# A change to a kernel

A Trainium2 kernel in Tile. Each change is traced through the code before it is run; then its result is given, and at the end why.

## The inputs

From the reference program:

~~~python
kernel_name = 'mk_conv_attn_hybrid_d2_conv_nchw256_76ff1d'
~~~

The reference program's inputs, by name, type and shape:

~~~text
x: float32 [2, 256, 56, 56]
L0_conv_w_qkv1: float32 [768, 256]
L0_conv_w_qkv2: float32 [768, 1, 3, 3]
L0_conv_rpb0: float32 [4, 13, 13]
L0_conv_rpb1: float32 [4, 13, 13]
L0_conv_w_proj: float32 [256, 256]
L1_attn_Wq: float32 [256, 256]
L1_attn_Wk: float32 [256, 256]
L1_attn_Wv: float32 [256, 256]
L1_attn_Wm: float32 [256, 256]
L1_attn_W1: float32 [512, 512]
L1_attn_W2: float32 [512, 256]
L1_attn_g1: float32 [256]
L1_attn_b1: float32 [256]
L1_attn_g2: float32 [256]
L1_attn_b2: float32 [256]
L1_ffn_Wr: float32 [256, 8]
L1_ffn_br: float32 [8]
L1_ffn_ln_g: float32 [8, 256]
L1_ffn_ln_b: float32 [8, 256]
L1_ffn_W1: float32 [8, 256, 1024]
L1_ffn_b1: float32 [8, 1024]
L1_ffn_W2: float32 [8, 1024, 256]
L1_ffn_b2: float32 [8, 256]
~~~

## The kernel

This version passes the check below. Parts that the changes do not touch are left out, as marked.

~~~python
from contextlib import ExitStack
import numpy as np
import concourse.bass as bass
import concourse.tile as tile
from concourse import mybir
from concourse.masks import make_identity
from concourse._compat import with_exitstack
F32 = mybir.dt.float32
AF = mybir.ActivationFunctionType
ALU = mybir.AluOpType
AX = mybir.AxisListType
PSUM = bass.MemoryType.PSUM
DRAM = bass.MemoryType.DRAM
P = 128
B, C, HH, WW = 2, 256, 56, 56
T = HH * WW
TT = 112
NT = T // TT
G = 448
NG = T // G
NH = 4
HD = 32
SCALE = HD**-0.5
NEG = -1e30
E = 8
FF = 1024
NJ = FF // P
def shape_constants():
    p = np.arange(P)
    g8 = ((p[:, None] // 8 == p[None] // 8) / 8.0).astype(np.float32)
    m32 = (p[:, None] // 32 == p[None] // 32).astype(np.float32)
    def col_mask(rows, n):
        c = np.tile(np.arange(n), rows)
        start = np.clip(c - 3, 0, n - 7)
        k = np.arange(n)[None]
        ok = (k >= start[:, None]) & (k < start[:, None] + 7)
        return np.where(ok, 0.0, NEG).astype(np.float32)
    def row_mask(rows, n):
        r = np.repeat(np.arange(rows), n)[:, None]
        j = np.arange(rows + 6)[None]
        return np.where((j >= r) & (j <= r + 6), 0.0, NEG).astype(np.float32)
    return {
        "c_g8": g8,
        "c_m32": m32,
        "c_cm0": col_mask(2, 56),
        "c_rm0": row_mask(2, 56),
        "c_cm1": col_mask(4, 28),
        "c_rm1": row_mask(4, 28),
        "c_iota": np.tile(np.arange(E, dtype=np.float32) - E, (TT, 1)),
    }
@with_exitstack
def hybrid_kernel(ctx: ExitStack, tc: tile.TileContext, a: dict, out: bass.AP):
    nc = tc.nc
    dram = ctx.enter_context(tc.tile_pool(name="dram", bufs=1, space=DRAM))
    const = ctx.enter_context(tc.tile_pool(name="const", bufs=1))
    tpool = ctx.enter_context(tc.tile_pool(name="tok", bufs=1))
    ident = const.tile([P, P], F32, name="ident")
    make_identity(nc, ident)
    mhalf = const.tile([P, 4], F32, name="mhalf")
    nc.vector.memset(mhalf, -0.5)
    t_sb = tpool.tile([TT, B * NT, C], F32, name="t_sb")
    def rstd_of(pool, var, eps, tag):
        n, m = var.shape
        r = pool.tile([n, m], F32, name=f"rs_{tag}", tag=f"rs_{tag}")
        nc.vector.tensor_scalar(r, var, eps, None, ALU.add)
        nc.gpsimd.tensor_tensor(r, r, mhalf[:n, :m], ALU.pow)
        return r
    def mean_var(pool, srcs, tag):
        n = len(srcs)
        st = pool.tile([TT, n, 6], F32, name=f"st_{tag}", tag=f"st_{tag}")
        mv = pool.tile([TT, n, 2], F32, name=f"mv_{tag}", tag=f"mv_{tag}")
        for i, s in enumerate(srcs):
            nc.vector.bn_stats(st[:, i, :], s)
            nc.vector.bn_aggr(mv[:, i, :], st[:, i, :])
        return mv
    def norm(out_, in_, mv, rstd, i):
        nc.vector.tensor_scalar(
            out_, in_, mv[:, i, 0:1], rstd[:, i : i + 1], ALU.subtract, ALU.mult
        )
    evac_n = [0]
    def evac(dst, src):
        evac_n[0] += 1
        if evac_n[0] % 2:
            nc.scalar.copy(dst, src)
        else:
            nc.vector.tensor_copy(dst, src)
    yd = [dram.tile([3 * C, T], F32, name=f"yd{b}") for b in range(B)]
    with ExitStack() as ph:
        wp = ph.enter_context(tc.tile_pool(name="p1w", bufs=1))
        xp = ph.enter_context(tc.tile_pool(name="p1x", bufs=2))
        yp = ph.enter_context(tc.tile_pool(name="p1y", bufs=2))
        cp = ph.enter_context(tc.tile_pool(name="p1c", bufs=3))
        sp = ph.enter_context(tc.tile_pool(name="p1s", bufs=2))
        ps_t = ph.enter_context(tc.tile_pool(name="p1pt", bufs=2, space=PSUM))
        ps_y = ph.enter_context(tc.tile_pool(name="p1py", bufs=3, space=PSUM))
        ps_c = ph.enter_context(tc.tile_pool(name="p1pc", bufs=2, space=PSUM))
        ps_g = ph.enter_context(tc.tile_pool(name="p1pg", bufs=1, space=PSUM))
        xv = a["x"].rearrange("b (ct p) h w -> b p ct (h w)", p=P)
        xs = []
        for b in range(B):
            x_sb = xp.tile([P, 2, T], F32, name="x_sb")
# ... lines 102 to 105 left out
        g8 = wp.tile([P, P], F32, name="g8")
        nc.sync.dma_start(g8, a["c_g8"])
        wq1 = wp.tile([P, 2, 3 * C], F32, name="wq1")
        nc.sync.dma_start(wq1, a["w_qkv1_t"].rearrange("(ct p) o -> p ct o", p=P))
        w2 = wp.tile([P, 6, 9], F32, name="w2")
# ... lines 111 to 115 left out
        for oc in on_pe:
            d = wp.tile([P, 9, P], F32, name=f"diag{oc}")
# ... lines 118 to 120 left out
        for b in range(B):
            x_sb = xs[b]
            st = sp.tile([P, 2, NG, 6], F32, name="st")
            mv = sp.tile([P, 2, 2], F32, name="mv")
# ... lines 125 to 128 left out
            gps = ps_g.tile([P, 4], F32, name="gps")
            gm = sp.tile([P, 2], F32, name="gm")
            nc.tensor.matmul(gps[:, 0:2], g8, mv[:, :, 0], start=True, stop=True)
            nc.vector.tensor_copy(gm, gps[:, 0:2])
            dv = sp.tile([P, 2], F32, name="dv")
# ... lines 134 to 138 left out
            for i in range(NT // 2):
                tp = ps_t.tile([TT, 2, C], F32, name="tp")
# ... lines 141 to 154 left out
            for oc in range(6):
                ypad = yp.tile([P, HH + 2, WW + 2], F32, name="ypad")
# ... lines 157 to 164 left out
                for g in range(NG):
                    py = ps_y.tile([P, G], F32, name="py")
# ... lines 167 to 178 left out
                for hf in range(2):
                    r0 = hf * HH // 2
                    yc = cp.tile([P, HH // 2, WW], F32, name="yc")
                    if oc in on_pe:
                        for g0, rows in ((0, 8), (8, 8), (16, 8), (24, 4)):
                            pc = ps_c.tile([P, 8, WW], F32, name="pc")
# ... lines 185 to 208 left out
    with ExitStack() as ph:
        bp = ph.enter_context(tc.tile_pool(name="p2b", bufs=1))
        kvp = ph.enter_context(tc.tile_pool(name="p2kv", bufs=2))
        op = ph.enter_context(tc.tile_pool(name="p2o", bufs=1))
        ldp = ph.enter_context(tc.tile_pool(name="p2l", bufs=2))
        qp = ph.enter_context(tc.tile_pool(name="p2q", bufs=2))
        ap_ = ph.enter_context(tc.tile_pool(name="p2a", bufs=4))
        sm = ph.enter_context(tc.tile_pool(name="p2s", bufs=4))
        ps_s = ph.enter_context(tc.tile_pool(name="p2ps", bufs=2, space=PSUM))
        ps_p = ph.enter_context(tc.tile_pool(name="p2pp", bufs=2, space=PSUM))
        ps_o = ph.enter_context(tc.tile_pool(name="p2po", bufs=1, space=PSUM))
        ps_m = ph.enter_context(tc.tile_pool(name="p2pm", bufs=1, space=PSUM))
        wpr = bp.tile([P, 2, C], F32, name="wpr")
        nc.sync.dma_start(wpr, a["w_proj_t"].rearrange("(s p) o -> p s o", p=P))
        bt, bi = [], []
        for s, (rows, n, nm, shift) in enumerate(((2, 56, 12, 1), (4, 28, 10, 3))):
            pitch = n + 12
            wide = n * (pitch + 1)
            row = ldp.tile([NH * 13, 13], F32, name=f"rrow{s}", bufs=1)
            nc.sync.dma_start(row, a[f"L0_conv_rpb{s}"].rearrange("h i j -> (h i) j"))
            pad = ldp.tile([NH * 13, n, pitch + 1], F32, name=f"rpad{s}", tag="rpad", bufs=1)
# ... lines 230 to 233 left out
            rp = dram.tile([NH * 13, wide], F32, name=f"rp{s}")
            nc.sync.dma_start(rp, pad.rearrange("p c x -> p (c x)"))
            cm = bp.tile([TT, n], F32, name=f"cm{s}")
            nc.sync.dma_start(cm, a[f"c_cm{s}"])
            rm = bp.tile([TT, rows + 6], F32, name=f"rm{s}")
            nc.sync.dma_start(rm, a[f"c_rm{s}"])
            tb = bp.tile([TT, NH, nm, n], F32, name=f"bt{s}")
# ... lines 241 to 252 left out
            ti = bp.tile([TT, NH, rows + 6, n], F32, name=f"bi{s}")
# ... lines 254 to 262 left out
        def attend(qT, kT, k0, nk, bias, chunks):
            po = ps_o.tile([P, TT], F32, name="po")
            for pr in range(2):
                s_ps = ps_s.tile([TT, 2, 512], F32, name="s_ps")
# ... lines 267 to 271 left out
                s_sb = ap_.tile([TT, 2, G], F32, name="s_sb")
                sv = s_sb[:, :, :nk]
                nc.vector.tensor_tensor(sv, s_ps[:, :, :nk], bias[:, 2 * pr : 2 * pr + 2, :], ALU.add)
                nmx = sm.tile([TT, 2], F32, name="nmx")
                nc.vector.tensor_reduce(nmx, sv, AX.X, ALU.max, negate=True)
                den = sm.tile([TT, 2], F32, name="den")
# ... lines 278 to 282 left out
                rden = sm.tile([TT, 2], F32, name="rden")
# ... lines 284 to 288 left out
                for j in range(2):
                    h = 2 * pr + j
                    hs = slice(HD * h, HD * (h + 1))
                    pt = ps_p.tile([TT, 4, TT], F32, name="pt")
                    pT = ap_.tile([TT, 4, TT], F32, name="pT")
# ... lines 294 to 308 left out
        for b in range(B):
            ytok = yd[b].rearrange("c t -> (c t)").rearrange("(n f) -> n f", f=3 * C)
            ysub = ytok.rearrange("(r pi c pj) f -> pi pj r c f", pi=2, pj=2, c=28)
            oT1 = op.tile([P, T], F32, name="oT1")
            oT1v = oT1.rearrange("p (r pi c pj) -> p pi pj r c", pi=2, pj=2, c=28)
            f = P
            v1 = kvp.tile([TT, 4, 8, P], F32, name="v1", tag="v")
            kT = kvp.tile([P, 4, 784], F32, name="kT1", tag="kT", bufs=1)
            for pi in range(2):
                for pj in range(2):
                    kk = 2 * pi + pj
                    y1 = ysub[pi, pj]
                    k_ld = ldp.tile([TT, 8, P], F32, name="k_ld")
                    q_ld = ldp.tile([TT, 7, P], F32, name="q_ld")
# ... lines 323 to 329 left out
                    pm = ps_m.tile([P, G], F32, name="pm")
# ... lines 331 to 333 left out
                    pm = ps_m.tile([P, G], F32, name="pm")
# ... lines 335 to 340 left out
                    qT = qp.tile([P, 7, TT], F32, name="qT1", tag="qT")
                    for j0, j1 in ((0, 4), (4, 7)):
                        pm = ps_m.tile([P, G], F32, name="pm")
# ... lines 344 to 373 left out
            v0 = kvp.tile([TT, 29, P], F32, name="v0", tag="v")
            kT = kvp.tile([P, T], F32, name="kT0", tag="kT", bufs=1)
# ... lines 376 to 379 left out
            for g in range(NG + 1):
                pm = ps_m.tile([P, G], F32, name="pm")
                k_ld = ldp.tile([TT, 8, P], F32, name="k_ld")
# ... lines 383 to 396 left out
            for i in range(NT):
                if i % 4 == 0:
                    q_ld = ldp.tile([TT, 7, P], F32, name="q_ld")
                    nc.sync.dma_start(q_ld[:, 0:4, :], qall[:, i : i + 4, 0:P])
                    pm = ps_m.tile([P, G], F32, name="pm")
                    for j in range(4):
                        nc.tensor.transpose(pm[:, j * TT : (j + 1) * TT], q_ld[:, j, :], ident[:TT, :TT])
                    qT = qp.tile([P, 7, TT], F32, name="qT0", tag="qT")
# ... lines 405 to 419 left out
                o0 = qp.tile([P, TT], F32, name="o0")
                nc.scalar.copy(o0, po)
                pj_ = ps_m.tile([TT, C], F32, name="pj", tag="pm")
                nc.tensor.matmul(pj_, oT1[:, i * TT : (i + 1) * TT], wpr[:, 1, :], start=True, stop=False)
                nc.tensor.matmul(pj_, o0, wpr[:, 0, :], start=False, stop=True)
                ti = t_sb[:, b * NT + i, :]
                nc.vector.tensor_tensor(ti, pj_, ti, ALU.add)
    w1p = ctx.enter_context(tc.tile_pool(name="moew1", bufs=2))
    xtp = ctx.enter_context(tc.tile_pool(name="xT", bufs=1))
    w_all_p = ctx.enter_context(tc.tile_pool(name="wall", bufs=1))
    xT = [xtp.tile([P, 2, T], F32, name=f"xT{b}") for b in range(B)]
    w_all = w_all_p.tile([TT, B * NT, E], F32, name="w_all")
    def load_w1(e):
        w1e = w1p.tile([P, 2, FF], F32, name="w1e")
        nc.sync.dma_start(w1e, a["L1_ffn_W1"][e].rearrange("(ct p) f -> p ct f", p=P))
        return w1e
    w1_next = load_w1(0)
    with ExitStack() as ph:
        wp = ph.enter_context(tc.tile_pool(name="p3w", bufs=1))
        wk = ph.enter_context(tc.tile_pool(name="p3k", bufs=2))
        big = ph.enter_context(tc.tile_pool(name="p3g", bufs=1))
        sm = ph.enter_context(tc.tile_pool(name="p3s", bufs=3))
        ps_b = ph.enter_context(tc.tile_pool(name="p3pb", bufs=4, space=PSUM))
        ps_2 = ph.enter_context(tc.tile_pool(name="p3p2", bufs=2, space=PSUM))
        ps_k = ph.enter_context(tc.tile_pool(name="p3pk", bufs=1, space=PSUM))
        def load(name, src, shape):
            w = wp.tile(shape, F32, name=name)
            nc.gpsimd.dma_start(w, src)
            return w
        def rows(name, n):
            return a[name].rearrange("(k p) o -> p k o", p=P)
        wkv = wp.tile([P, 2, 2 * C], F32, name="wkv")
        nc.gpsimd.dma_start(wkv[:, :, 0:C], rows("L1_attn_Wk", 2))
        nc.gpsimd.dma_start(wkv[:, :, C : 2 * C], rows("L1_attn_Wv", 2))
        wq = load("wq", rows("L1_attn_Wq", 2), [P, 2, C])
# ... lines 455 to 457 left out
        wr = load("wr", rows("L1_ffn_Wr", 2), [P, 2, E])
        m32 = load("m32", a["c_m32"], [P, P])
        iota = load("iota", a["c_iota"], [TT, E])
        b2e = load("b2e", a["L1_ffn_b2"], [E, C])
        g1b1 = wp.tile([P, 2, 2], F32, name="g1b1")
        with nc.allow_non_contiguous_dma(reason="512 values"):
# ... lines 464 to 469 left out
        brb = load("brb", a["L1_ffn_br"].partition_broadcast(TT), [TT, E])
        def elu1(dst, src, tag):
            m = wk.tile(list(src.shape), F32, name=f"elu_{tag}", tag=f"elu_{tag}")
            nc.vector.tensor_scalar(m, src, 0.0, None, ALU.min)
            nc.scalar.activation(m, m, AF.Exp)
            nc.vector.scalar_tensor_tensor(dst, src, 0.0, m, ALU.max, ALU.add)
        def transpose_tile(pts, k, src):
            for ct in range(2):
                nc.tensor.transpose(
                    pts[ct][:, k * TT : (k + 1) * TT], src[:, ct * P : (ct + 1) * P], ident[:TT, :TT]
                )
        def bc(x, n):
            return x.unsqueeze(2).to_broadcast([x.shape[0], x.shape[1], n])
        def top_two(lg, wout):
            mx = sm.tile([TT, 4], F32, name="mx")
            p = sm.tile([TT, 4, E], F32, name="prob")
            iob = iota.unsqueeze(1).to_broadcast([TT, 4, E])
            nc.vector.tensor_tensor(p, lg, brb.unsqueeze(1).to_broadcast([TT, 4, E]), ALU.add)
            nc.vector.tensor_reduce(mx, p, AX.X, ALU.max)
            nc.vector.tensor_tensor(p, p, bc(mx, E), ALU.subtract)
            nc.scalar.activation(p, p, AF.Exp)
            ms, ohs = [], []
            for k in range(2):
                m = sm.tile([TT, 4], F32, name=f"m{k}")
                oh = sm.tile([TT, 4, E], F32, name=f"oh{k}")
                ix = sm.tile([TT, 4], F32, name=f"ix{k}")
                nc.vector.tensor_reduce(m, p, AX.X, ALU.max)
                nc.vector.tensor_tensor(oh, p, bc(m, E), ALU.is_equal)
                nc.vector.tensor_tensor(oh, oh, iob, ALU.mult)
                nc.vector.tensor_reduce(ix, oh, AX.X, ALU.min)
                nc.vector.tensor_tensor(oh, iob, bc(ix, E), ALU.is_equal)
                if k == 0:
                    nc.vector.scalar_tensor_tensor(p, oh, -4.0, p, ALU.mult, ALU.add)
                ms.append(m)
                ohs.append(oh)
            r = sm.tile([TT, 4], F32, name="rsum")
            nc.vector.tensor_tensor(r, ms[0], ms[1], ALU.add)
            nc.vector.reciprocal(r, r)
            for k in range(2):
                nc.vector.tensor_tensor(ms[k], ms[k], r, ALU.mult)
                nc.vector.tensor_tensor(ohs[k], ohs[k], bc(ms[k], E), ALU.mult)
            nc.vector.tensor_tensor(wout, ohs[0], ohs[1], ALU.add)
        for b in range(B):
            kvps = [ps_k.tile([P, P + 1], F32, name=f"kvps{hg}") for hg in range(2)]
            for g in range(NG):
                n0 = b * NT + 4 * g
                tiles = [t_sb[:, n0 + k, :] for k in range(4)]
                mv = mean_var(sm, tiles, "t")
                rs = rstd_of(sm, mv[:, :, 1], 1e-5, "t")
                xt = wk.tile([TT, 4, C], F32, name="xt")
                pts = [ps_b.tile([P, G], F32, name="pts", tag="pb") for _ in range(2)]
# ... lines 521 to 526 left out
                for ct in range(2):
                    evac(xT[b][:, ct, g * G : (g + 1) * G], pts[ct])
                for k in range(4):
                    i = 4 * g + k
                    kv = ps_b.tile([TT, 2 * C], F32, name="kv", tag="pb")
                    for ct in range(2):
                        nc.tensor.matmul(
                            kv, xT[b][:, ct, i * TT : (i + 1) * TT], wkv[:, ct, :],
                            start=(ct == 0), stop=(ct == 1),
                        )
                    ks = wk.tile([TT, C], F32, name="ks")
                    elu1(ks, kv[:, 0:C], "k")
                    vs = wk.tile([TT, 2, P + 1], F32, name="vs")
# ... lines 540 to 547 left out
            for hg in range(2):
                kvm = wk.tile([P, P], F32, name=f"kvm{hg}")
                nc.vector.scalar_tensor_tensor(kvm, kvps[hg][:, 0:P], 1.0 / T, m32, ALU.mult, ALU.mult)
                kcol = sm.tile([P, 1], F32, name=f"kcol{hg}")
                nc.vector.tensor_copy(kcol, kvps[hg][:, P : P + 1])
                ksm = wk.tile([P, P], F32, name=f"ksm{hg}")
# ... lines 554 to 556 left out
            def attend_merge(g):
                cols = slice(g * G, (g + 1) * G)
                qT = big.tile([P, 2, G], F32, name="qTl")
                msgT = big.tile([P, 2, G], F32, name="msgT")
                for oc in range(2):
                    pq = ps_b.tile([P, G], F32, name="pq", tag="pb")
                    for ct in range(2):
                        nc.tensor.matmul(
                            pq, wq[:, ct, oc * P : (oc + 1) * P], xT[b][:, ct, cols],
# ... lines 566 to 568 left out
                for hg in range(2):
                    pn = ps_b.tile([P, G], F32, name="pn", tag="pb")
                    pd = ps_b.tile([P, G], F32, name="pd", tag="pb")
                    nc.tensor.matmul(pd, ksb[hg], qT[:, hg, :], start=True, stop=True)
                    nc.tensor.matmul(pn, kvb[hg], qT[:, hg, :], start=True, stop=True)
                    z = wk.tile([P, G], F32, name="z")
# ... lines 575 to 577 left out
                pts = [ps_b.tile([P, G], F32, name="pts", tag="pb") for _ in range(2)]
                for pr in range(2):
                    pm = ps_2.tile([TT, 2, C], F32, name="pm2")
# ... lines 581 to 589 left out
                    mn = wk.tile([TT, 2, C], F32, name="mn")
# ... lines 591 to 593 left out
                m2T = big.tile([P, 2, G], F32, name="m2T", bufs=2)
# ... lines 595 to 599 left out
            def feed_forward(g, m2T):
                cols = slice(g * G, (g + 1) * G)
                n0 = b * NT + 4 * g
                hT = big.tile([P, 4, G], F32, name="hTl")
                for oc in range(4):
                    p1 = ps_b.tile([P, G], F32, name="p1", tag="pb")
                    for k in range(4):
                        rhs = xT[b][:, k, cols] if k < 2 else m2T[:, k - 2, :]
                        nc.tensor.matmul(
                            p1, fw1[:, k, oc * P : (oc + 1) * P], rhs, start=(k == 0), stop=(k == 3)
                        )
                    nc.scalar.activation(hT[:, oc, :], p1, AF.Relu)
                for pr in range(2):
                    pm = ps_2.tile([TT, 2, C], F32, name="pm2")
# ... lines 614 to 622 left out
                    mn = wk.tile([TT, 2, C], F32, name="mn")
# ... lines 624 to 627 left out
                    nc.gpsimd.tensor_tensor(mn, mn, b2.unsqueeze(1).to_broadcast([TT, 2, C]), ALU.add)
                    nc.gpsimd.tensor_tensor(tt, tt, mn, ALU.add)
            def route(g):
                cols = slice(g * G, (g + 1) * G)
                n0 = b * NT + 4 * g
                tiles = [t_sb[:, n0 + k, :] for k in range(4)]
                mv = mean_var(sm, tiles, "t")
                rs = rstd_of(sm, mv[:, :, 1], 1e-5, "t")
                xt = wk.tile([TT, 4, C], F32, name="xt")
                pts = [ps_b.tile([P, G], F32, name="pts", tag="pb") for _ in range(2)]
                for k in range(4):
                    norm(xt[:, k, :], tiles[k], mv, rs, k)
                    transpose_tile(pts, k, xt[:, k, :])
                x2T = big.tile([P, 2, G], F32, name="x2T")
                for ct in range(2):
                    evac(x2T[:, ct, :], pts[ct])
                mv = mean_var(sm, [xt[:, k, :] for k in range(4)], "t")
                rs = rstd_of(sm, mv[:, :, 1], 1e-5, "t")
                pts = [ps_b.tile([P, G], F32, name="pts", tag="pb") for _ in range(2)]
                for k in range(4):
                    norm(xt[:, k, :], xt[:, k, :], mv, rs, k)
                    transpose_tile(pts, k, xt[:, k, :])
                for ct in range(2):
                    evac(xT[b][:, ct, cols], pts[ct])
                pl = ps_2.tile([TT, 4, E], F32, name="pl", tag="pm2")
                for k in range(4):
                    for ct in range(2):
                        nc.tensor.matmul(
                            pl[:, k, :], x2T[:, ct, k * TT : (k + 1) * TT], wr[:, ct, :],
                            start=(ct == 0), stop=(ct == 1),
                        )
                wg = w_all[:, n0 : n0 + 4, :]
                top_two(pl, wg)
                pw = ps_2.tile([E, 4, TT], F32, name="pw", tag="pm2")
                for k in range(4):
                    nc.tensor.transpose(pw[:, k, :], w_all[:, n0 + k, :], ident[:TT, :TT])
                wT = sm.tile([E, 4, TT], F32, name="wT", bufs=2)
                nc.scalar.copy(wT, pw)
                for pr in range(2):
                    pm = ps_2.tile([TT, 2, C], F32, name="pm2")
                    for k in range(2):
                        nc.tensor.matmul(pm[:, k, :], wT[:, 2 * pr + k, :], b2e, start=True, stop=True)
                    tt = t_sb[:, n0 + 2 * pr : n0 + 2 * pr + 2, :]
                    nc.vector.tensor_tensor(tt, pm, tt, ALU.add)
# ... lines 672 to 679 left out
    with ExitStack() as ph:
        wp = ph.enter_context(tc.tile_pool(name="p4w", bufs=1))
        w2p = ph.enter_context(tc.tile_pool(name="p4w2", bufs=2))
        xp = ph.enter_context(tc.tile_pool(name="p4x", bufs=2))
        hp = ph.enter_context(tc.tile_pool(name="p4h", bufs=2))
        ps_h = ph.enter_context(tc.tile_pool(name="p4ph", bufs=4, space=PSUM))
        ps_y = ph.enter_context(tc.tile_pool(name="p4py", bufs=2, space=PSUM))
        ps_t = ph.enter_context(tc.tile_pool(name="p4pt", bufs=2, space=PSUM))
        lg = wp.tile([P, 2, E], F32, name="lg")
        nc.sync.dma_start(lg, a["ln_g_t"].rearrange("(ct p) e -> p ct e", p=P))
        lb = wp.tile([P, 2, E], F32, name="lb")
        nc.sync.dma_start(lb, a["ln_b_t"].rearrange("(ct p) e -> p ct e", p=P))
        b1 = wp.tile([P, NJ, E], F32, name="b1")
        nc.sync.dma_start(b1, a["b1_t"].rearrange("(j p) e -> p j e", p=P))
        ov = out.rearrange("b (ct p) h w -> b ct p (h w)", p=P)
        for e in range(E):
            w1e = w1_next
            w2e = w2p.tile([P, NJ, C], F32, name="w2e")
            nc.sync.dma_start(w2e, a["L1_ffn_W2"][e].rearrange("(j p) d -> p j d", p=P))
            if e + 1 < E:
                w1_next = load_w1(e + 1)
            for b in range(B):
                for g in range(NG):
                    n0 = b * NT + 4 * g
                    xe = xp.tile([P, 2, G], F32, name="xe")
                    for ct in range(2):
                        nc.vector.tensor_scalar(
                            xe[:, ct, :], xT[b][:, ct, g * G : (g + 1) * G],
                            lg[:, ct, e : e + 1], lb[:, ct, e : e + 1], ALU.mult, ALU.add,
                        )
                    hT = hp.tile([P, NJ, G], F32, name="hT")
                    for j in range(NJ):
                        p1 = ps_h.tile([P, G], F32, name="ph")
                        for ct in range(2):
                            nc.tensor.matmul(
                                p1, w1e[:, ct, j * P : (j + 1) * P], xe[:, ct, :],
                                start=(ct == 0), stop=(ct == 1),
                            )
                        nc.scalar.activation(hT[:, j, :], p1, AF.Gelu, bias=b1[:, j, e : e + 1])
                    for pr in range(2):
                        py = ps_y.tile([TT, 2, C], F32, name="py2")
                        for k in range(2):
                            n = 2 * pr + k
                            for j in range(NJ):
                                nc.tensor.matmul(
                                    py[:, k, :], hT[:, j, n * TT : (n + 1) * TT], w2e[:, j, :],
                                    start=(j == 0), stop=(j == NJ - 1),
                                )
                            tt = t_sb[:, n0 + n, :]
                            nc.vector.scalar_tensor_tensor(
                                tt, py[:, k, :], w_all[:, n0 + n, e : e + 1], tt, ALU.mult, ALU.add
                            )
                    if e == E - 1:
                        for ct in range(2):
                            pt = ps_t.tile([P, G], F32, name="pto")
                            for k in range(4):
                                nc.tensor.transpose(
                                    pt[:, k * TT : (k + 1) * TT],
                                    t_sb[:, n0 + k, ct * P : (ct + 1) * P],
                                    ident[:TT, :TT],
                                )
                            o_sb = xp.tile([P, G], F32, name="o_sb")
                            nc.vector.tensor_copy(o_sb, pt)
                            nc.sync.dma_start(ov[b, ct, :, g * G : (g + 1) * G], o_sb)
_SAME = [
# ... lines 745 to 749 left out
_TURNED = {
# ... lines 751 to 756 left out
def kernel(**inputs):
# ... lines 758 to 764 left out
    aps = {
        n[3:]: nc.dram_tensor(n, v.shape, mybir.dt.from_np(v.dtype), kind="ExternalInput").ap()
        for n, v in arrays.items()
    }
    out = nc.dram_tensor("out_0", (B, C, HH, WW), F32, kind="ExternalOutput").ap()
# ... lines 770 to 774 left out
~~~

## The check

Each version is built for the chip and then run in the instruction-level simulator with its race detector on. The run must end, and the outputs must be finite and agree with the reference within bounds. A version can fail by a data race, a semaphore race, a deadlock, NaN or inf, wrong values, a read of memory that it has not written, or a refusal by the build. The simulator fills memory that was never written with NaN and refuses most reads of bytes that still belong to an earlier tile. Tile gives a tile its slot at its first write; tiles of one tag take their slots in the order in which the code first writes them, while other ready work may be reordered; a deadlock over slots is found when the kernel is built. The race detector takes semaphore waits and drains, with what follows from them, as order. Queue order serves between TensorE's matmuls and transposes, except in the row-tile case below; on another engine it does not order a compute instruction's write after an earlier compute instruction's read, whatever the distance. It also counts as data races, when nothing orders them, two engines on one PSUM bank and 32-partition quadrant, reads included; two matmuls from different row tiles of one tiling mode into one bank and quadrant; and two Pool instructions in which different Q7 cores both read or both write the same 16 partitions, the cores being counted from each operand's start partition. A wait on an engine's compute instruction covers its earlier compute instructions. Most reads of SBUF or PSUM bytes last written under another tensor's name are refused, padding included.

## Change 1, to the kernel above

~~~diff
--- before.py
+++ after.py
@@ -25,6 +25,13 @@
 E = 8
 FF = 1024
 NJ = FF // P
+N = B * T
+K = 2
+ST = 256
+RG = T * B + ST
+NTL = (N * K + E * (ST - 1)) // ST
+NDUM = NTL - N * K // ST
+XW = C + 2
 def shape_constants():
     p = np.arange(P)
     g8 = ((p[:, None] // 8 == p[None] // 8) / 8.0).astype(np.float32)
@@ -39,6 +46,8 @@
         r = np.repeat(np.arange(rows), n)[:, None]
         j = np.arange(rows + 6)[None]
         return np.where((j >= r) & (j <= r + 6), 0.0, NEG).astype(np.float32)
+    fill = np.zeros((E + NDUM, ST, XW), np.float32)
+    fill[:, :, C] = N * K + np.arange((E + NDUM) * ST).reshape(-1, ST)
     return {
         "c_g8": g8,
         "c_m32": m32,
@@ -46,6 +55,17 @@
         "c_rm0": row_mask(2, 56),
         "c_cm1": col_mask(4, 28),
         "c_rm1": row_mask(4, 28),
+        "c_tri": (np.arange(TT)[:, None] < np.arange(TT)[None]).astype(np.float32),
+        "c_ebase": np.tile(np.arange(E, dtype=np.float32) * RG, (P, 1)),
+        "c_dest": (
+            K * (np.arange(B * NT)[None, :, None] * TT + np.arange(TT)[:, None, None])
+            + np.arange(K)[None, None]
+        ).astype(np.float32),
+        "c_fill": fill,
+        "c_steps": np.tile(ST * np.arange(N // ST + 1, dtype=np.float32), (P, 1)),
+        "c_cum": np.tile((np.arange(E)[:, None] >= np.arange(E)[None]).astype(np.float32), (P, 1, 1)),
+        "c_tile": np.tile(np.arange(NTL, dtype=np.float32), (P, 1)),
+        "c_e": np.tile(np.arange(E, dtype=np.float32), (P, 1)),
         "c_iota": np.tile(np.arange(E, dtype=np.float32) - E, (TT, 1)),
     }
 @with_exitstack
@@ -77,6 +97,13 @@
         nc.vector.tensor_scalar(
             out_, in_, mv[:, i, 0:1], rstd[:, i : i + 1], ALU.subtract, ALU.mult
         )
+    def scatter(dst, index, src, group):
+        ins = nc.gpsimd.indirect_dma_start(
+            out=dst[:, :], out_offset=bass.IndirectOffsetOnAxis(ap=index, axis=0),
+            in_=src, in_offset=None,
+        )
+        tc.declare_no_dep(ins.ins, group=group, reason="rows of their own")
+        tc.add_to_no_dep_group(group, ins.ins)
     evac_n = [0]
     def evac(dst, src):
         evac_n[0] += 1
@@ -424,20 +451,18 @@
                 nc.tensor.matmul(pj_, o0, wpr[:, 0, :], start=False, stop=True)
                 ti = t_sb[:, b * NT + i, :]
                 nc.vector.tensor_tensor(ti, pj_, ti, ALU.add)
-    w1p = ctx.enter_context(tc.tile_pool(name="moew1", bufs=2))
-    xtp = ctx.enter_context(tc.tile_pool(name="xT", bufs=1))
-    w_all_p = ctx.enter_context(tc.tile_pool(name="wall", bufs=1))
-    xT = [xtp.tile([P, 2, T], F32, name=f"xT{b}") for b in range(B)]
-    w_all = w_all_p.tile([TT, B * NT, E], F32, name="w_all")
-    def load_w1(e):
-        w1e = w1p.tile([P, 2, FF], F32, name="w1e")
-        nc.sync.dma_start(w1e, a["L1_ffn_W1"][e].rearrange("(ct p) f -> p ct f", p=P))
-        return w1e
-    w1_next = load_w1(0)
+    xs = dram.tile([E * RG + NDUM * ST, XW], F32, name="xs")
+    y2 = dram.tile([K * N + (E + NDUM) * ST, C], F32, name="y2")
+    for i in range(NDUM):
+        nc.sync.dma_start(xs[E * RG + i * ST : E * RG + (i + 1) * ST, :], a["c_fill"][E + i])
+    rtp = ctx.enter_context(tc.tile_pool(name="rt", bufs=1))
+    cnt = rtp.tile([TT, E], F32, name="cnt")
+    nc.gpsimd.memset(cnt, 0.0)
     with ExitStack() as ph:
         wp = ph.enter_context(tc.tile_pool(name="p3w", bufs=1))
         wk = ph.enter_context(tc.tile_pool(name="p3k", bufs=2))
         big = ph.enter_context(tc.tile_pool(name="p3g", bufs=1))
+        xtp = ph.enter_context(tc.tile_pool(name="xT", bufs=2))
         sm = ph.enter_context(tc.tile_pool(name="p3s", bufs=3))
         ps_b = ph.enter_context(tc.tile_pool(name="p3pb", bufs=4, space=PSUM))
         ps_2 = ph.enter_context(tc.tile_pool(name="p3p2", bufs=2, space=PSUM))
@@ -458,7 +483,11 @@
         wr = load("wr", rows("L1_ffn_Wr", 2), [P, 2, E])
         m32 = load("m32", a["c_m32"], [P, P])
         iota = load("iota", a["c_iota"], [TT, E])
-        b2e = load("b2e", a["L1_ffn_b2"], [E, C])
+        tri = load("tri", a["c_tri"], [TT, TT])
+        ebase = load("ebase", a["c_ebase"][:TT, :], [TT, E])
+        dest = load("dest", a["c_dest"], [TT, B * NT, K])
+        ones = wp.tile([TT, TT], F32, name="ones")
+        nc.gpsimd.memset(ones, 1.0)
         g1b1 = wp.tile([P, 2, 2], F32, name="g1b1")
         with nc.allow_non_contiguous_dma(reason="512 values"):
             for k, name in enumerate(("L1_attn_g1", "L1_attn_b1")):
@@ -480,11 +509,12 @@
                 )
         def bc(x, n):
             return x.unsqueeze(2).to_broadcast([x.shape[0], x.shape[1], n])
-        def top_two(lg, wout):
+        def top_two(lg, scale, row):
             mx = sm.tile([TT, 4], F32, name="mx")
             p = sm.tile([TT, 4, E], F32, name="prob")
             iob = iota.unsqueeze(1).to_broadcast([TT, 4, E])
-            nc.vector.tensor_tensor(p, lg, brb.unsqueeze(1).to_broadcast([TT, 4, E]), ALU.add)
+            nc.vector.tensor_tensor(p, lg, bc(scale, E), ALU.mult)
+            nc.vector.tensor_tensor(p, p, brb.unsqueeze(1).to_broadcast([TT, 4, E]), ALU.add)
             nc.vector.tensor_reduce(mx, p, AX.X, ALU.max)
             nc.vector.tensor_tensor(p, p, bc(mx, E), ALU.subtract)
             nc.scalar.activation(p, p, AF.Exp)
@@ -506,10 +536,10 @@
             nc.vector.tensor_tensor(r, ms[0], ms[1], ALU.add)
             nc.vector.reciprocal(r, r)
             for k in range(2):
-                nc.vector.tensor_tensor(ms[k], ms[k], r, ALU.mult)
-                nc.vector.tensor_tensor(ohs[k], ohs[k], bc(ms[k], E), ALU.mult)
-            nc.vector.tensor_tensor(wout, ohs[0], ohs[1], ALU.add)
+                nc.vector.tensor_tensor(row[:, :, k, C + 1], ms[k], r, ALU.mult)
+            return ohs
         for b in range(B):
+            xT = xtp.tile([P, 2, T], F32, name="xT")
             kvps = [ps_k.tile([P, P + 1], F32, name=f"kvps{hg}") for hg in range(2)]
             for g in range(NG):
                 n0 = b * NT + 4 * g
@@ -525,13 +555,13 @@
                     t_sb[:, n0 : n0 + 4, :], t_sb[:, n0 : n0 + 4, :], xt, ALU.add
                 )
                 for ct in range(2):
-                    evac(xT[b][:, ct, g * G : (g + 1) * G], pts[ct])
+                    evac(xT[:, ct, g * G : (g + 1) * G], pts[ct])
                 for k in range(4):
                     i = 4 * g + k
                     kv = ps_b.tile([TT, 2 * C], F32, name="kv", tag="pb")
                     for ct in range(2):
                         nc.tensor.matmul(
-                            kv, xT[b][:, ct, i * TT : (i + 1) * TT], wkv[:, ct, :],
+                            kv, xT[:, ct, i * TT : (i + 1) * TT], wkv[:, ct, :],
                             start=(ct == 0), stop=(ct == 1),
                         )
                     ks = wk.tile([TT, C], F32, name="ks")
@@ -562,7 +592,7 @@
                     pq = ps_b.tile([P, G], F32, name="pq", tag="pb")
                     for ct in range(2):
                         nc.tensor.matmul(
-                            pq, wq[:, ct, oc * P : (oc + 1) * P], xT[b][:, ct, cols],
+                            pq, wq[:, ct, oc * P : (oc + 1) * P], xT[:, ct, cols],
                             start=(ct == 0), stop=(ct == 1),
                         )
                     elu1(qT[:, oc, :], pq, "q")
@@ -604,7 +634,7 @@
                 for oc in range(4):
                     p1 = ps_b.tile([P, G], F32, name="p1", tag="pb")
                     for k in range(4):
-                        rhs = xT[b][:, k, cols] if k < 2 else m2T[:, k - 2, :]
+                        rhs = xT[:, k, cols] if k < 2 else m2T[:, k - 2, :]
                         nc.tensor.matmul(
                             p1, fw1[:, k, oc * P : (oc + 1) * P], rhs, start=(k == 0), stop=(k == 3)
                         )
@@ -628,27 +658,29 @@
                     nc.gpsimd.tensor_tensor(mn, mn, b2.unsqueeze(1).to_broadcast([TT, 2, C]), ALU.add)
                     nc.gpsimd.tensor_tensor(tt, tt, mn, ALU.add)
             def route(g):
-                cols = slice(g * G, (g + 1) * G)
                 n0 = b * NT + 4 * g
                 tiles = [t_sb[:, n0 + k, :] for k in range(4)]
                 mv = mean_var(sm, tiles, "t")
                 rs = rstd_of(sm, mv[:, :, 1], 1e-5, "t")
-                xt = wk.tile([TT, 4, C], F32, name="xt")
+                u = sm.tile([TT, 4], F32, name="u")
+                nc.vector.tensor_tensor(u, mv[:, :, 1], rs, ALU.mult)
+                nc.vector.tensor_tensor(u, u, rs, ALU.mult)
+                nc.vector.tensor_scalar(u, u, 1e-5, None, ALU.add)
+                rs2 = sm.tile([TT, 4], F32, name="rs2")
+                nc.gpsimd.tensor_tensor(rs2, u, mhalf[:TT, :], ALU.pow)
+                sd2 = sm.tile([TT, 4], F32, name="sd2")
+                nc.vector.tensor_tensor(sd2, u, rs2, ALU.mult)
+                nc.vector.tensor_tensor(rs, rs, rs2, ALU.mult)
+                row = wk.tile([TT, 4, K, XW], F32, name="row")
                 pts = [ps_b.tile([P, G], F32, name="pts", tag="pb") for _ in range(2)]
                 for k in range(4):
-                    norm(xt[:, k, :], tiles[k], mv, rs, k)
-                    transpose_tile(pts, k, xt[:, k, :])
+                    norm(row[:, k, 0, 0:C], tiles[k], mv, rs, k)
+                    transpose_tile(pts, k, row[:, k, 0, 0:C])
+                nc.gpsimd.tensor_copy(row[:, :, 1, 0:C], row[:, :, 0, 0:C])
+                nc.gpsimd.tensor_copy(row[:, :, :, C], dest[:, n0 : n0 + 4, :])
                 x2T = big.tile([P, 2, G], F32, name="x2T")
                 for ct in range(2):
                     evac(x2T[:, ct, :], pts[ct])
-                mv = mean_var(sm, [xt[:, k, :] for k in range(4)], "t")
-                rs = rstd_of(sm, mv[:, :, 1], 1e-5, "t")
-                pts = [ps_b.tile([P, G], F32, name="pts", tag="pb") for _ in range(2)]
-                for k in range(4):
-                    norm(xt[:, k, :], xt[:, k, :], mv, rs, k)
-                    transpose_tile(pts, k, xt[:, k, :])
-                for ct in range(2):
-                    evac(xT[b][:, ct, cols], pts[ct])
                 pl = ps_2.tile([TT, 4, E], F32, name="pl", tag="pm2")
                 for k in range(4):
                     for ct in range(2):
@@ -656,19 +688,28 @@
                             pl[:, k, :], x2T[:, ct, k * TT : (k + 1) * TT], wr[:, ct, :],
                             start=(ct == 0), stop=(ct == 1),
                         )
-                wg = w_all[:, n0 : n0 + 4, :]
-                top_two(pl, wg)
-                pw = ps_2.tile([E, 4, TT], F32, name="pw", tag="pm2")
+                ohs = top_two(pl, sd2, row)
+                m = sm.tile([TT, 4, E], F32, name="chosen")
+                nc.vector.tensor_tensor(m, ohs[0], ohs[1], ALU.add)
+                before = sm.tile([TT, 4, E], F32, name="before")
+                nc.vector.tensor_copy(before[:, 0, :], cnt)
                 for k in range(4):
-                    nc.tensor.transpose(pw[:, k, :], w_all[:, n0 + k, :], ident[:TT, :TT])
-                wT = sm.tile([E, 4, TT], F32, name="wT", bufs=2)
-                nc.scalar.copy(wT, pw)
-                for pr in range(2):
-                    pm = ps_2.tile([TT, 2, C], F32, name="pm2")
-                    for k in range(2):
-                        nc.tensor.matmul(pm[:, k, :], wT[:, 2 * pr + k, :], b2e, start=True, stop=True)
-                    tt = t_sb[:, n0 + 2 * pr : n0 + 2 * pr + 2, :]
-                    nc.vector.tensor_tensor(tt, pm, tt, ALU.add)
+                    nxt = before[:, k + 1, :] if k < 3 else cnt
+                    nc.vector.tensor_tensor(nxt, before[:, k, :], m[:, k, :], ALU.add)
+                pp = ps_2.tile([TT, 4, E], F32, name="pp", tag="pm2")
+                nc.tensor.matmul(pp, tri, m, start=True, stop=False)
+                nc.tensor.matmul(pp, ones, before, start=False, stop=True)
+                slot = sm.tile([TT, 4, E], F32, name="slot")
+                nc.vector.tensor_tensor(slot, pp, ebase.unsqueeze(1).to_broadcast([TT, 4, E]), ALU.add)
+                si = sm.tile([TT, K, 4], mybir.dt.int32, name="si")
+                for k in range(K):
+                    sf = sm.tile([TT, 4], F32, name=f"sf{k}")
+                    nc.vector.tensor_tensor(ohs[k], ohs[k], slot, ALU.mult)
+                    nc.vector.tensor_reduce(sf, ohs[k], AX.X, ALU.add)
+                    nc.vector.tensor_copy(si[:, k, :], sf)
+                for k in range(4):
+                    for kk in range(K):
+                        scatter(xs, si[:, kk, k : k + 1], row[:, k, kk, :], "xs")
             m2Ts = {}
             for step in range(NG + 2):
                 if step < NG:
@@ -679,68 +720,159 @@
                     route(step - 2)
     with ExitStack() as ph:
         wp = ph.enter_context(tc.tile_pool(name="p4w", bufs=1))
-        w2p = ph.enter_context(tc.tile_pool(name="p4w2", bufs=2))
-        xp = ph.enter_context(tc.tile_pool(name="p4x", bufs=2))
+        w1p = ph.enter_context(tc.tile_pool(name="p4w1", bufs=3))
+        w2p = ph.enter_context(tc.tile_pool(name="p4w2", bufs=3))
+        xp = ph.enter_context(tc.tile_pool(name="p4x", bufs=3))
         hp = ph.enter_context(tc.tile_pool(name="p4h", bufs=2))
         ps_h = ph.enter_context(tc.tile_pool(name="p4ph", bufs=4, space=PSUM))
         ps_y = ph.enter_context(tc.tile_pool(name="p4py", bufs=2, space=PSUM))
         ps_t = ph.enter_context(tc.tile_pool(name="p4pt", bufs=2, space=PSUM))
-        lg = wp.tile([P, 2, E], F32, name="lg")
-        nc.sync.dma_start(lg, a["ln_g_t"].rearrange("(ct p) e -> p ct e", p=P))
-        lb = wp.tile([P, 2, E], F32, name="lb")
-        nc.sync.dma_start(lb, a["ln_b_t"].rearrange("(ct p) e -> p ct e", p=P))
-        b1 = wp.tile([P, NJ, E], F32, name="b1")
-        nc.sync.dma_start(b1, a["b1_t"].rearrange("(j p) e -> p j e", p=P))
+        def load(name, src, shape):
+            w = wp.tile(shape, F32, name=name)
+            nc.scalar.dma_start(w, src)
+            return w
+        sel = wp.tile([P, 4 + NJ, E], F32, name="sel")
+        nc.scalar.dma_start(sel[:, 0:2, :], a["ln_g_t"].rearrange("(ct p) e -> p ct e", p=P))
+        nc.scalar.dma_start(sel[:, 2:4, :], a["ln_b_t"].rearrange("(ct p) e -> p ct e", p=P))
+        nc.scalar.dma_start(sel[:, 4:, :], a["b1_t"].rearrange("(j p) e -> p j e", p=P))
+        ebase = load("ebase4", a["c_ebase"], [P, E])
+        steps = load("steps", a["c_steps"], [P, N // ST + 1])
+        cum = load("cum", a["c_cum"], [P, E, E])
+        tnum = load("tnum", a["c_tile"], [P, NTL])
+        enum = load("enum", a["c_e"], [P, E])
+        ones = wp.tile([TT, P], F32, name="ones4")
+        nc.vector.memset(ones, 1.0)
+        pc = ps_t.tile([P, E], F32, name="pc", tag="pt")
+        nc.tensor.matmul(pc, ones, cnt, start=True, stop=True)
+        ce = wp.tile([P, E], F32, name="ce")
+        nc.vector.tensor_copy(ce, pc)
+        endf = wp.tile([P, E], F32, name="endf")
+        nc.vector.tensor_tensor(endf, ce, ebase, ALU.add)
+        endi = wp.tile([P, E], mybir.dt.int32, name="endi")
+        nc.vector.tensor_copy(endi, endf)
+        ns = N // ST + 1
+        gt = wp.tile([P, E, ns], F32, name="gt")
+        nc.vector.tensor_tensor(
+            gt, ce.unsqueeze(2).to_broadcast([P, E, ns]),
+            steps.unsqueeze(1).to_broadcast([P, E, ns]), ALU.is_gt,
+        )
+        nt = wp.tile([P, E], F32, name="nt")
+        nc.vector.tensor_reduce(nt, gt, AX.X, ALU.add)
+        nc.vector.tensor_tensor(cum, cum, nt.unsqueeze(1).to_broadcast([P, E, E]), ALU.mult)
+        incl = wp.tile([P, E], F32, name="incl")
+        nc.vector.tensor_reduce(incl, cum, AX.X, ALU.add)
+        ge = wp.tile([P, NTL, E], F32, name="ge")
+        nc.vector.tensor_tensor(
+            ge, tnum.unsqueeze(2).to_broadcast([P, NTL, E]),
+            incl.unsqueeze(1).to_broadcast([P, NTL, E]), ALU.is_ge,
+        )
+        et = wp.tile([P, NTL], F32, name="et")
+        nc.vector.tensor_reduce(et, ge, AX.X, ALU.add)
+        nc.vector.tensor_scalar(et, et, float(E - 1), None, ALU.min)
+        tab = wp.tile([P, 2, NTL], mybir.dt.int32, name="tab")
+        nc.vector.tensor_copy(tab[:, 0, :], et)
+        skip = wp.tile([P, E], F32, name="skip")
+        nc.vector.tensor_scalar(skip, nt, -float(ST), float(RG), ALU.mult, ALU.add)
+        nc.vector.tensor_tensor(ge, ge, skip.unsqueeze(1).to_broadcast([P, NTL, E]), ALU.mult)
+        rt = wp.tile([P, NTL], F32, name="rt")
+        nc.vector.tensor_reduce(rt, ge, AX.X, ALU.add)
+        nc.vector.scalar_tensor_tensor(rt, tnum, float(ST), rt, ALU.mult, ALU.add)
+        nc.vector.tensor_copy(tab[:, 1, :], rt)
+        oh = wp.tile([P, NTL, E], F32, name="oh")
+        nc.vector.tensor_tensor(
+            oh, et.unsqueeze(2).to_broadcast([P, NTL, E]),
+            enum.unsqueeze(1).to_broadcast([P, NTL, E]), ALU.is_equal,
+        )
+        def value(ap, top):
+            return nc.values_load(
+                ap, engines=[mybir.EngineType.SP], min_val=0, max_val=top,
+                skip_runtime_bounds_check_because="ranks and tile numbers are bounded by the counts",
+            )
+        for e in range(E):
+            r = value(endi[0:1, e : e + 1], E * RG - ST)
+            nc.sync.dma_start(xs[bass.ds(r, ST), :], a["c_fill"][e])
+        def fetch(t):
+            e = value(tab[0:1, 0, t : t + 1], E - 1)
+            r = value(tab[0:1, 1, t : t + 1], E * RG + (NDUM - 1) * ST)
+            xr = xp.tile([P, 2, XW], F32, name="xr")
+            nc.sync.dma_start(xr, xs[bass.ds(r, ST), :].rearrange("(p j) c -> p j c", j=2))
+            w1e = w1p.tile([P, 2, FF], F32, name="w1e")
+            nc.sync.dma_start(
+                w1e, a["L1_ffn_W1"][bass.ds(e, 1)].rearrange("one (ct p) f -> p (one ct) f", p=P)
+            )
+            w2e = w2p.tile([P, NJ, C], F32, name="w2e")
+            nc.sync.dma_start(
+                w2e, a["L1_ffn_W2"][bass.ds(e, 1)].rearrange("one (j p) d -> p (one j) d", p=P)
+            )
+            b2e = xp.tile([P, C], F32, name="b2e")
+            nc.sync.dma_start(
+                b2e, a["L1_ffn_b2"][bass.ds(e, 1)].rearrange("one d -> (one d)").partition_broadcast(P)
+            )
+            return xr, w1e, w2e, b2e
+        for t in range(NTL):
+            xr, w1e, w2e, b2e = fetch(t)
+            idi = xp.tile([P, 2], mybir.dt.int32, name="idi")
+            nc.vector.tensor_copy(idi, xr[:, :, C])
+            so = xp.tile([P, 4 + NJ, E], F32, name="so")
+            nc.gpsimd.tensor_tensor(
+                so, sel, oh[:, t, :].unsqueeze(1).to_broadcast([P, 4 + NJ, E]), ALU.mult
+            )
+            sv = xp.tile([P, 4 + NJ], F32, name="sv")
+            nc.vector.tensor_reduce(sv, so, AX.X, ALU.add)
+            px = ps_t.tile([P, 2, 2, P], F32, name="px", tag="pt")
+            for ct in range(2):
+                for j in range(2):
+                    nc.tensor.transpose(px[:, ct, j, :], xr[:, j, ct * P : (ct + 1) * P], ident)
+            xe = xp.tile([P, 2, ST], F32, name="xe")
+            for ct in range(2):
+                nc.vector.tensor_scalar(
+                    xe[:, ct, :], px[:, ct, :, :].rearrange("p j t -> p (j t)"),
+                    sv[:, ct : ct + 1], sv[:, 2 + ct : 3 + ct], ALU.mult, ALU.add,
+                )
+            hT = hp.tile([P, NJ, ST], F32, name="hT")
+            for j in range(NJ):
+                p1 = ps_h.tile([P, ST], F32, name="ph")
+                for ct in range(2):
+                    nc.tensor.matmul(
+                        p1, w1e[:, ct, j * P : (j + 1) * P], xe[:, ct, :],
+                        start=(ct == 0), stop=(ct == 1),
+                    )
+                nc.scalar.activation(hT[:, j, :], p1, AF.Gelu, bias=sv[:, 4 + j : 5 + j])
+            py = ps_y.tile([P, 2, C], F32, name="py2")
+            for h in range(2):
+                for j in range(NJ):
+                    nc.tensor.matmul(
+                        py[:, h, :], hT[:, j, h * P : (h + 1) * P], w2e[:, j, :],
+                        start=(j == 0), stop=(j == NJ - 1),
+                    )
+            yt = xp.tile([P, 2, C], F32, name="yt")
+            nc.vector.tensor_tensor(yt, py, b2e.unsqueeze(1).to_broadcast([P, 2, C]), ALU.add)
+            for h in range(2):
+                nc.gpsimd.tensor_scalar(
+                    yt[:, h, :], yt[:, h, :], xr[:, h, C + 1 : C + 2], 1.0, ALU.mult, ALU.mult
+                )
+                scatter(y2, idi[:, h : h + 1], yt[:, h, :], "y2")
         ov = out.rearrange("b (ct p) h w -> b ct p (h w)", p=P)
-        for e in range(E):
-            w1e = w1_next
-            w2e = w2p.tile([P, NJ, C], F32, name="w2e")
-            nc.sync.dma_start(w2e, a["L1_ffn_W2"][e].rearrange("(j p) d -> p j d", p=P))
-            if e + 1 < E:
-                w1_next = load_w1(e + 1)
-            for b in range(B):
-                for g in range(NG):
-                    n0 = b * NT + 4 * g
-                    xe = xp.tile([P, 2, G], F32, name="xe")
-                    for ct in range(2):
-                        nc.vector.tensor_scalar(
-                            xe[:, ct, :], xT[b][:, ct, g * G : (g + 1) * G],
-                            lg[:, ct, e : e + 1], lb[:, ct, e : e + 1], ALU.mult, ALU.add,
-                        )
-                    hT = hp.tile([P, NJ, G], F32, name="hT")
-                    for j in range(NJ):
-                        p1 = ps_h.tile([P, G], F32, name="ph")
-                        for ct in range(2):
-                            nc.tensor.matmul(
-                                p1, w1e[:, ct, j * P : (j + 1) * P], xe[:, ct, :],
-                                start=(ct == 0), stop=(ct == 1),
-                            )
-                        nc.scalar.activation(hT[:, j, :], p1, AF.Gelu, bias=b1[:, j, e : e + 1])
-                    for pr in range(2):
-                        py = ps_y.tile([TT, 2, C], F32, name="py2")
-                        for k in range(2):
-                            n = 2 * pr + k
-                            for j in range(NJ):
-                                nc.tensor.matmul(
-                                    py[:, k, :], hT[:, j, n * TT : (n + 1) * TT], w2e[:, j, :],
-                                    start=(j == 0), stop=(j == NJ - 1),
-                                )
-                            tt = t_sb[:, n0 + n, :]
-                            nc.vector.scalar_tensor_tensor(
-                                tt, py[:, k, :], w_all[:, n0 + n, e : e + 1], tt, ALU.mult, ALU.add
-                            )
-                    if e == E - 1:
-                        for ct in range(2):
-                            pt = ps_t.tile([P, G], F32, name="pto")
-                            for k in range(4):
-                                nc.tensor.transpose(
-                                    pt[:, k * TT : (k + 1) * TT],
-                                    t_sb[:, n0 + k, ct * P : (ct + 1) * P],
-                                    ident[:TT, :TT],
-                                )
-                            o_sb = xp.tile([P, G], F32, name="o_sb")
-                            nc.vector.tensor_copy(o_sb, pt)
-                            nc.sync.dma_start(ov[b, ct, :, g * G : (g + 1) * G], o_sb)
+        yv = y2[0 : K * N, :].rearrange("(n p two) c -> p n two c", p=TT, two=K)
+        for b in range(B):
+            for g in range(NG):
+                n0 = b * NT + 4 * g
+                yr = hp.tile([TT, 4, K, C], F32, name="yr")
+                nc.sync.dma_start(yr, yv[:, n0 : n0 + 4])
+                tt = t_sb[:, n0 : n0 + 4, :]
+                nc.gpsimd.tensor_tensor(yr[:, :, 0, :], yr[:, :, 0, :], yr[:, :, 1, :], ALU.add)
+                nc.vector.tensor_tensor(tt, tt, yr[:, :, 0, :], ALU.add)
+                for ct in range(2):
+                    pt = ps_t.tile([P, G], F32, name="pto", tag="pt")
+                    for k in range(4):
+                        nc.tensor.transpose(
+                            pt[:, k * TT : (k + 1) * TT],
+                            t_sb[:, n0 + k, ct * P : (ct + 1) * P],
+                            ident[:TT, :TT],
+                        )
+                    o_sb = xp.tile([P, G], F32, name="o_sb")
+                    evac(o_sb, pt)
+                    nc.scalar.dma_start(ov[b, ct, :, g * G : (g + 1) * G], o_sb)
 _SAME = [
     "x", "L0_conv_w_qkv2", "L0_conv_rpb0", "L0_conv_rpb1",
     "L1_attn_Wq", "L1_attn_Wk", "L1_attn_Wv", "L1_attn_Wm", "L1_attn_W1", "L1_attn_W2",
~~~

### Trace

1. The hunks in order.
 - Constants: N=6272, K=2, ST=256, RG=6528, NTL=14584//256=56, NDUM=56-49=7, XW=258.
 - `shape_constants`: `fill` [15,256,258] and tables c_tri, c_ebase, c_dest, c_steps, c_cum, c_tile, c_e.
 - `scatter`: an indirect DMA from the Pool queue, in a no-dependence group.
 - Between phases: DRAM `xs` [54016,258] and `y2` [16384,256], dummy fills, `cnt` in a new pool; the old w1, xT and w_all pools go.
 - Phase 3: `xT` becomes a two-slot tile per batch; `route` uses one norm, counts slots and scatters rows; `top_two` takes `scale` and `row`; b2 leaves.
 - Phase 4: expert tables, SP register loads, 56 tiles of 256 rows, a scatter into `y2`, then a combining pass. PSUM tag "pt" is shared by pc, px and pto.

2. Norm algebra. The old code normalised twice and routed on the first result. Now `u = var*rs*rs + 1e-5`, which is the variance of the first result plus eps; `rs2 = u^-0.5`, `sd2 = u*rs2 = sqrt(u)`, and `rs` becomes rs*rs2. So `row` holds the second normalisation (the first result has mean zero up to rounding), and `nc.vector.tensor_tensor(p, lg, bc(scale, E), ALU.mult)` multiplies the logits back by sqrt(u) before the router bias is added. The order scale, then bias is right. `pl` is the only PSUM input there. Rounding could flip a near tie between experts, but only within fp32 error.

3. Slot counting. matmul computes lhsT.T @ rhs, so `tri` (p<q) gives the count of earlier partitions in the same 112-token tile, and `ones` with `before` sums the per-partition counts of all earlier tiles. For k=0, `before[:,0]` is `cnt`; for k=3, `nxt` is `cnt`, so the running count survives to the next group. Each `before` slice is written before it is read (0 by the copy, 1 to 3 by the adds). `cnt` itself is first written by the Pool memset. Do the two experts of a token clash? After k=0 the top probability 1 gets -4, so the second choice is another expert. Slots are unique per expert, at most 6271 + 7*6528 = 51967, exact in fp32.

4. Does the order inside `route` hold for `ohs`? `m` is taken from the one-hots before `ohs[k]` is overwritten by its product with `slot`, and the old line that multiplied them by the weights is gone. The reduce with add then yields the single slot number. `row` bytes: columns 0..255 of copy 0 by `norm`, of copy 1 by the Pool copy, column 256 from `dest`, column 257 by `top_two`. All 258 are written before the scatter.

5. Is any `xs` row read unwritten? Expert e ends at e*RG+count. The tail fill writes 256 rows from there; the last possible end is 51968+256 = 52224 = E*RG, inside. An expert with count c reads ceil(c/256)*256 rows, at most c+255. `steps` has 25 entries, 0 to 6144, so nt is ceil(c/256), 25 at c=6272 and 0 at c=0. Covered.

6. Tile table, by hand. For t in expert e, `ge` is one for each finished expert, and rt = 256t + sum(RG-256nt) = e*RG + 256*(tile within e). Past the last real tile all eight are one: rt = 8*RG + 256*(t-total). The total is at least 49, so the last is 52224 + 6*256 = 53760, the bound given to `value`, and 53760+256 = 54016 is the height of `xs`. The total is at most 56, so no real tile is lost. `et` is clipped to 7 for dummies. The dummy regions were filled by the seven DMAs before phase 3.

7. Destination rows. Real ids are 2*(n*112+p)+k, matching `"(n p two) c -> p n two c"`. Filler ids start at 12544 and run to 16383, the end of `y2`. Every id occurs once over all tiles, because a tail fill is read only in its own expert and dummies have their own ids. So each indirect DMA has unique indices, which the Trainium skill's DMA page demands. All 12544 real rows get written before the combine reads them.

8. Row order in a tile. `"(p j) c -> p j c"` puts row 2p+j at [p,j]. px is [ct, j, t], xe columns are j*128+t, py[:,h] uses hT columns h*128.., so py[p,h] is row [p,j=h]; `idi[:, h]` and `xr[:, h, C+1]` match. b2 is added before the gate, as in w*(y+b2). Filler gates are 0 and filler data 0, so results stay finite.

9. Ordering. Are the scatters a race on one DRAM tensor? They are let loose only against members of their group, and by steps 3 and 7 the rows written are disjoint. The dummy fills precede the scatters and the tail fills and fetches follow; none is in the group, so ordinary dependences on `dst[:, :]` order them. How `declare_no_dep` keeps all group members as writers for a later reader is inside the builder; a detector going by the whole `dst` extent rather than by rows would object. That stays an open risk. `row` (two slots) and `si` are released only after the scatter that reads them, an accessor of those tiles.

10. Banks and space. Phase 4 PSUM: 4+2+2 = 8; px is 2*2*128*4 = 2048 bytes, py2 2048, pto 1792, each one bank. The combine's transposes start after the pt slots return. Phase 3 stays 4+2+2; pp is 128 bytes. Phase 4 SBUF is about 57 KiB of t_sb, 48 of weights, 28 in xp, 32 in hp and some 7 of tables: about 172 KiB, clear of 208. Phase 3 loses w1e (16384), w_all (1792), wT (3584) and b2e (1024), and gains `row` 16512 and about 3 KiB of small tiles: no growth.

11. Engine legality. Pool compute operands are all SBUF, so, sel, yt, row, dest and yr among them. DMA touches no PSUM. Indirect DMA issues from Pool, as required. No DMA casts: `idi`, `si`, `tab` are cast on VectorE. All Pool operands start at partition 0, so the Q7 cores match. b2e goes from [1,256] to a partition broadcast; a source may repeat.

12. SP registers: 8 + 112 loads from `endi` and `tab`, all int32 and written before. They depend only on the tables, so a scheduler might pull many ahead of their DMAs; whether the allocator would then run short, the Trainium skill does not say. Slots: xr, w1e, w2e and b2e are each allocated once per tile in one order with three slots, and their readers never wait on a later fetch, so no cycle shows.

13. Kernel inputs: the new c_ tables reach `a` through lines left out of `kernel`; nothing printed contradicts that.

14. Weighing. Index arithmetic, coverage, banks and space close exactly. What remains are builder matters: the no-dependence group and register pressure. The riskiest access is the unordered scatter into `xs`, closed by the unique slots from `tri`, `ones` and `ebase`. The forecast is a pass, with a race on the scatters as the next likeliest end.

Verdict before the run: it passes the check (chance of passing: 69 in 100).

### Result

The version passed the check. It also gave the right result on a Trainium2 chip.

## Why change 1 passed

A near version failed with a data race:

~~~text
RaceCondition: Single-core race (core 0)
WRITE(y2_10424) without proper synchronization with prior op WRITE(y2_10424) that updates DMASW3_49 to 480, but this WRITE only waited on DMASW3_49 >= 464. Both are SDMA packets (numbered per (queue, engine) ring, over the whole run, in the order their producers registered them): prior is packet #235 on SWDGE queue 0 (qPoolDynamic) engine 0; current is packet #237 on SWDGE queue 0 (qPoolDynamic) engine 0: same ring (engine 0), but no packet from #235 up to (not including) #237 carries DMB or WB, and a bit on the later packet itself orders nothing before it. Remedy: DMB or WB on the earlier pac [cut]
[cut]
~~~

From that version to this one:

~~~diff
--- before.py
+++ after.py
@@ -47,6 +47,6 @@
         j = np.arange(rows + 6)[None]
         return np.where((j >= r) & (j <= r + 6), 0.0, NEG).astype(np.float32)
-    fill = np.zeros((ST, XW), np.float32)
-    fill[:, C] = N * K + np.arange(ST)
+    fill = np.zeros((E + NDUM, ST, XW), np.float32)
+    fill[:, :, C] = N * K + np.arange((E + NDUM) * ST).reshape(-1, ST)
     return {
         "c_g8": g8,
@@ -453,7 +453,7 @@
                 nc.vector.tensor_tensor(ti, pj_, ti, ALU.add)
     xs = dram.tile([E * RG + NDUM * ST, XW], F32, name="xs")
-    y2 = dram.tile([K * N + ST, C], F32, name="y2")
+    y2 = dram.tile([K * N + (E + NDUM) * ST, C], F32, name="y2")
     for i in range(NDUM):
-        nc.sync.dma_start(xs[E * RG + i * ST : E * RG + (i + 1) * ST, :], a["c_fill"])
+        nc.sync.dma_start(xs[E * RG + i * ST : E * RG + (i + 1) * ST, :], a["c_fill"][E + i])
     rtp = ctx.enter_context(tc.tile_pool(name="rt", bufs=1))
     cnt = rtp.tile([TT, E], F32, name="cnt")
@@ -791,5 +791,5 @@
         for e in range(E):
             r = value(endi[0:1, e : e + 1], E * RG - ST)
-            nc.sync.dma_start(xs[bass.ds(r, ST), :], a["c_fill"])
+            nc.sync.dma_start(xs[bass.ds(r, ST), :], a["c_fill"][e])
         def fetch(t):
             e = value(tab[0:1, 0, t : t + 1], E - 1)
~~~

The easiest place to break is `scatter(y2, idi[:, h : h + 1], yt[:, h, :], "y2")`. `declare_no_dep` removes the order between members of group "y2", so two scatters may be in flight together and are safe only if no `y2` row is named twice.

Real rows take distinct ids from `c_dest`. Filler rows take theirs from `fill[:, :, C] = N * K + np.arange((E + NDUM) * ST).reshape(-1, ST)`: 15 blocks of 256, ids 12544 to 16383, with `y2` enlarged to 16384 rows. Expert e's tail uses block e and dummy i uses block `E + i`, and each `xs` row is read by one tile at most.

In the near version one block of 256 ids served every tail and every dummy. Ids within one scatter were still distinct, but padding in different tiles named the same `y2` rows. The message reports two writes of one `y2` tensor: the later waited for `DMASW3_49 >= 464` while the earlier raises it to 480, both on one ring with no barrier bit between. The message does not name the two. The lines that differ change only the filler ids and the room for them, and the ids within one tile are distinct, so the two are scatters of padding from different tiles.

The deciding rule comes from the message: the same ring does not order two writes when no packet from the earlier up to the later carries DMB or WB. The Trainium skill's DMA page also says that two DMAs through one engine are not ordered.

The trace in hindsight. Steps 7 and 9 decided it: separate filler blocks, hence disjoint rows for unordered scatters.

Step 7 has one false statement, "Every id occurs once over all tiles". Each occurs at most once: 56 tiles hold 14336 rows, less 12544 real ones, so 1792 of the 3840 filler ids are used. Its conclusion survives. Its uniqueness "each indirect DMA" would also have held in the near version; uniqueness across DMAs was what mattered, as step 9 says for the group.

Step 9's doubt about `declare_no_dep` and a whole-extent detector, and step 12's about SP registers, were guesses about the builder and the detector; the pass settles both for this version. Step 13 rested on left-out lines of `kernel`. Step 14 named the scatter into `xs` as the riskiest access, but the near version broke at `y2`. Step 10's "about 57 KiB of t_sb" is 57344 bytes, which is 56 KiB; the total stays clear of 208. The remaining recounted numbers hold.

To carry over. When scatters into one DRAM tensor are declared free of dependences on each other, check that destination rows are distinct across all of them, padding and dummy rows included, and not merely within each DMA.
